# A change to a kernel

A Trainium2 kernel in Tile. Each change is traced through the code before it is run; then its result is given, and at the end why.

## The inputs

From the reference program:

~~~python
kernel_name = 'mk_decoder_postln_d2_seqx_r4_c6d460'
~~~

The reference program's inputs, by name, type and shape:

~~~text
x: float32 [4, 512, 512]
ctx_1024: float32 [4, 512, 256]
L0_attn_q_w: float32 [512, 512]
L0_attn_q_b: float32 [512]
L0_attn_k_w: float32 [512, 512]
L0_attn_k_b: float32 [512]
L0_attn_v_w: float32 [512, 512]
L0_attn_v_b: float32 [512]
L0_attn_o_w: float32 [512, 512]
L0_attn_o_b: float32 [512]
L0_xattn_in_proj_w: float32 [512, 256]
L0_xattn_conv_w: float32 [512, 1, 4]
L0_xattn_conv_b: float32 [512]
L0_xattn_x_proj_w: float32 [48, 512]
L0_xattn_dt_proj_w: float32 [512, 16]
L0_xattn_dt_proj_b: float32 [512]
L0_xattn_A_log: float32 [512, 16]
L0_xattn_D: float32 [512]
L0_ffn_w_fc: float32 [1280, 512]
L0_ffn_w_proj: float32 [512, 1280]
L1_attn_weight_qkv: float32 [768, 512]
L1_attn_weight_proj: float32 [512, 512]
L1_xattn_Wq: float32 [512, 2048]
L1_xattn_Wk: float32 [256, 2048]
L1_xattn_Wv: float32 [256, 2048]
L1_xattn_Wo: float32 [2048, 512]
L1_xattn_gq: float32 [128]
L1_xattn_gk: float32 [128]
L1_ffn_lut: float32 [16]
L1_ffn_gate_idx: int32 [1376, 512]
L1_ffn_up_idx: int32 [1376, 512]
L1_ffn_down_idx: int32 [512, 1376]
~~~

## The kernel

This version passes the check below.

~~~python
from collections import deque
from contextlib import ExitStack
import numpy as np
import concourse.bass as bass
import concourse.tile as tile
from concourse import mybir
from concourse.masks import make_identity
from concourse._compat import with_exitstack
F32 = mybir.dt.float32
F32R = mybir.dt.float32r
I32 = mybir.dt.int32
AF = mybir.ActivationFunctionType
ALU = mybir.AluOpType
AX = mybir.AxisListType
NB = 4
T = 512
D = 512
SP_QUADS = (
    (-2.321687378756357, 0.43240706918640565),
    (-1.4247363777333693, 2.702104908211726),
    (-0.0822521082478041, 3.2574703000495675),
    (1.0093577039499766, 1.1060629067889431),
)
SP_LEAD = 0.005232681294100975
FILL = dict(pre=(1, 1, 1, 1), mid=(2, 2, 1, 1), qkv=(1, 1, 0, 0), out=((1, 1), (1, 1), (0, 0), (0, 0)), rms=(1, 1, 0, 0))
F1_IN = (None, None, 0, 1)
LUT_AT = 2
MAGIC = 1597463040.0
SQ128 = 11.313708498984761
@with_exitstack
def decoder_kernel(ctx: ExitStack, tc: tile.TileContext, a: dict, out: bass.AP):
    nc = tc.nc
    V, S, G, PE, DM = nc.vector, nc.scalar, nc.gpsimd, nc.tensor, nc.sync
    def pool(name, bufs, **kw):
        return ctx.enter_context(tc.tile_pool(name=name, bufs=bufs, **kw))
    cpool = pool("c", 1)
    psa = pool("psa", 1, space=bass.MemoryType.PSUM)
    psm = pool("psm", 4, space=bass.MemoryType.PSUM)
    dram = pool("dr", 1, space=bass.MemoryType.DRAM)
    sb = pool("sb", 2)
    def mm_ps():
        return psm.tile([128, 512], F32, tag="mm", name="mmps")
    def tile2(tag, bufs, dt=F32, shape=(128, 512)):
        return sb.tile(list(shape), dt, tag=tag, name=tag, bufs=bufs)
    def tmp():
        return tile2("tmp", 5)
    ident = cpool.tile([128, 128], F32, name="ident")
    make_identity(nc, ident[:])
    ones32 = cpool.tile([128, 32], F32, name="ones32")
    V.memset(ones32[:], 1.0 / 128)
    onesN = cpool.tile([128, 128], F32, name="onesN")
    V.memset(onesN[:], 1.0)
    ones2 = cpool.tile([128, 128], F32R, name="ones2")
    V.tensor_copy(ones2[:], onesN[:])
    mask32 = cpool.tile([128, 128], F32, name="mask32")
    V.memset(mask32[:], 0.0)
    mask4 = cpool.tile([128, 4], F32, name="mask4")
    V.memset(mask4[:], 0.0)
    for j in range(4):
        V.memset(mask32[32 * j:32 * j + 32, 32 * j:32 * j + 32], 1.0)
        V.memset(mask4[32 * j:32 * j + 32, j:j + 1], 1.0)
    def cload(name, shape):
        t = cpool.tile(list(shape), F32, name="c_" + name)
        DM.dma_start(t[:], a[name])
        return t
    conv_w = cload("conv_w", (128, 4, 4))
    conv_b = cload("conv_b", (128, 4))
    dtb = cload("dt_b", (128, 4))
    Dp = cload("Dp", (128, 4))
    V.tensor_scalar(Dp[:], Dp[:], 0.5, None, ALU.mult)
    Aneg = cload("A_log", (128, 64))
    S.activation(Aneg[:], Aneg[:], AF.Exp)
    V.tensor_scalar(Aneg[:], Aneg[:], -1.0, None, ALU.mult)
    xpw = cload("x_projT", (128, 4, 128))
    bq = cload("q_b", (128, 4))
    xsc = cpool.tile([128, 1], F32, name="xsc")
    V.memset(xsc[:], 0.5)
    V.tensor_reduce(xsc[0:32, :], ident[0:32, 16:32], AX.X, ALU.add)
    V.tensor_scalar(xsc[0:32, :], xsc[0:32, :], -0.25, 0.5, ALU.mult, ALU.add)
    nbq = cpool.tile([128, 4], F32, name="nbq")
    V.tensor_scalar(nbq[:], bq[:], -1.0, None, ALU.mult)
    spc = cpool.tile([128, 4], F32, name="spc")
    for i, (qa, _) in enumerate(SP_QUADS):
        V.memset(spc[:, i:i + 1], qa)
    browt = cpool.tile([66, 512], F32R, name="browt")
    dtw = cload("dt_projT", (128, 128))
    brow = {}
    dA = []
    NDA = 2
    for i in range(NDA):
        t = cpool.tile([128, 2, 512], F32, name=f"dA{i}")
        G.memset(t[:, :, 0:1], 0.0)
        dA.append(t)
    dA_i = [0]
    gqk = cpool.tile([128, 1], F32, name="gqk")
    nguard = cpool.tile([128, 1], F32, name="nguard")
    lutb = cpool.tile([128, 16], F32, name="lutb")
    lutd = cpool.tile([128, 8], F32, name="lutd")
    def consts_brow():
        for bi, nm in enumerate(("k_b", "v_b", "o_b")):
            p0 = 32 * bi
            r0 = tmp()
            hi, lo = tile2("hh", 3, F32R), tile2("hl", 3, F32R)
            DM.dma_start(r0[0:1, :], a[nm])
            V.tensor_copy(hi[0:1, :], r0[0:1, :])
            V.tensor_tensor(lo[0:1, :], r0[0:1, :], hi[0:1, :], ALU.subtract)
            DM.dma_start(browt[p0:p0 + 1, :].bitcast(F32), hi[0:1, :].bitcast(F32))
            DM.dma_start(browt[p0 + 1:p0 + 2, :].bitcast(F32), lo[0:1, :].bitcast(F32))
            brow[nm] = (ones2[p0:p0 + 2, :], browt[p0:p0 + 2, :])
    def consts_late():
        gq = cload("gq", (128, 1))
        gk = cload("gk", (128, 1))
        V.tensor_tensor(gqk[:], gq[:], gk[:], ALU.mult)
        DM.dma_start(lutb[:], a["lut"].broadcast_to([128, 16]))
        lv = lutb[:].rearrange("p (j two) -> p j two", two=2)
        V.tensor_tensor(lutd[:], lv[:, :, 1], lv[:, :, 0], ALU.subtract)
        grow = tmp()
        DM.dma_start(grow[:, 0:128], a["gq_row"].broadcast_to([128, 128]))
        DM.dma_start(grow[:, 128:256], a["gk_row"].broadcast_to([128, 128]))
        V.tensor_tensor(grow[:, 0:128], grow[:, 0:128], grow[:, 128:256], ALU.mult)
        V.scalar_tensor_tensor(grow[:, 128:256], grow[:, 0:128], -1.0, grow[:, 0:128], ALU.mult, ALU.max)
        V.tensor_reduce(nguard[:], grow[:, 128:256], AX.X, ALU.max)
        V.tensor_scalar(nguard[:], nguard[:], -SQ128, 60.0, ALU.mult, ALU.add)
        V.tensor_scalar(nguard[:], nguard[:], 0.0, None, ALU.min)
    def dscr(name, shape, dt=F32):
        return dram.tile(list(shape), dt, name="d_" + name, tag="d_" + name)
    NCH = dict(q_w=4, k_w=4, v_w=4, o_w=4, in_w=2, wq_a=4, wkv_a=2, wp_a=4,
               Wq=16, Wk=8, Wv=8, Wo=16, gate=10, up=10, down=10)
    wsc = {k: [dscr(f"{k}{c}", (128, 2, 512)) for c in range(n)] for k, n in NCH.items()}
    wsc["gateL"] = [dscr("gateL", (128, 2, 384))]
    wsc["upL"] = [dscr("upL", (128, 2, 384))]
    wsc["downL"] = [dscr("downL", (96, 2, 512))]
    wsc["fc"] = [dscr(f"fc{c}", (128, 512)) for c in range(10)]
    wsc["pj"] = [dscr(f"pj{c}", (128, 512)) for c in range(10)]
    wsc["ctx"] = [dscr(f"ctx{c}", (128, 2, 512)) for c in range(8)]
    x1_d = [[dscr(f"x1_{b}_{k}", (128, 512)) for k in range(4)] for b in range(NB)]
    xs_d = [[dscr(f"xs_{b}_{k}", (128, 512)) for k in range(4)] for b in range(NB)]
    xo_d = [[dscr(f"xo_{b}_{k}", (128, 512)) for k in range(4)] for b in range(NB)]
    bc_d = [dscr(f"bc{b}", (32, 512)) for b in range(NB)]
    K_d = [[dscr(f"K{b}_{h}", (128, 2, 512)) for h in range(16)] for b in range(NB)]
    V_d = [[[dscr(f"V{b}_{g}_{k}", (128, 4, 129)) for k in range(4)] for g in range(4)] for b in range(NB)]
    sk_d = [[dscr(f"sk{b}_{g}", (4, 512)) for g in range(4)] for b in range(NB)]
    sq_d = [[dscr(f"sq{b}_{g}", (4, 512)) for g in range(4)] for b in range(NB)]
    rq_d = [[dscr(f"rq{b}_{g}", (4, 512)) for g in range(4)] for b in range(NB)]
    kv_d = [[dscr(f"kv{b}_{k}", (128, 256)) for k in range(4)] for b in range(NB)]
    def split_raw(src, hi, lo, p=128):
        raw = tile2("xe", 2)
        DM.dma_start(raw[:p], src)
        S.copy(hi, raw[:p])
        G.tensor_tensor(lo, raw[:p], hi, ALU.subtract)
    have = set()
    def wload(name, c, p=128, w=512, keep=True):
        t = sb.tile([128, 2, w], F32R, tag="wst", name="wst", bufs=6)
        if (name, c) in have or name in ("gate", "up", "down", "gateL", "upL", "downL"):
            DM.dma_start(t[:p].bitcast(F32), wsc[name][c])
        else:
            split_raw(a[name][c], t[:p, 0, :], t[:p, 1, :], p)
            if keep:
                G.dma_start(wsc[name][c], t[:p].bitcast(F32))
                have.add((name, c))
        return t
    tern = {}
    def tern_stats(name):
        acc = cpool.tile([128, 10], F32, name="ta_" + name)
        for c in range(10):
            raw = tile2("rb", 2)
            DM.dma_start(raw[:], a[name][c])
            S.activation(raw[:], raw[:], AF.Abs, accum_out=acc[:, c:c + 1])
        s1 = cpool.tile([128, 1], F32, name="ts_" + name)
        V.tensor_reduce(s1[:], acc[:], AX.X, ALU.add)
        ps = mm_ps()
        PE.matmul(ps[:, 0:1], onesN[:], s1[:], start=True, stop=True)
        m = cpool.tile([128, 3], F32, name="tm_" + name)
        V.tensor_scalar(m[:, 0:1], ps[:, 0:1], 1.0 / 655360.0, 1e-5, ALU.mult, ALU.max)
        V.tensor_scalar(m[:, 1:2], m[:, 0:1], 0.7, None, ALU.mult)
        V.tensor_scalar(m[:, 2:3], m[:, 1:2], -1.0, None, ALU.mult)
        tern[name] = m
    def tern_scale():
        s = cpool.tile([128, 1], F32, name="tsc")
        mf, mp = tern["fc"], tern["pj"]
        V.tensor_tensor(s[:], mf[:, 0:1], mf[:, 0:1], ALU.mult)
        V.tensor_tensor(s[:], s[:], mp[:, 0:1], ALU.mult)
        tern["all"] = s
    def tern_prep(name):
        m = tern[name]
        for c in range(10):
            for o in (0, 256):
                q = sb.tile([128, 256], F32, tag="l_leaf", name="l_leaf", bufs=4)
                lt = sb.tile([128, 256], F32, tag="l_bit", name="l_bit", bufs=4)
                raw = q[:]
                DM.dma_start(raw, a[name][c][:, o:o + 256])
                V.tensor_scalar(lt[:], raw, m[:, 2:3], None, ALU.is_lt)
                V.scalar_tensor_tensor(q[:], raw, m[:, 1:2], lt[:], ALU.is_gt, ALU.subtract)
                G.dma_start(wsc[name][c][:, o:o + 256], q[:])
    def tern_load(name, c):
        q = tile2("pt", 4, F32R)
        DM.dma_start(q[:].bitcast(F32), wsc[name][c])
        return q
    def prep_lut(name, c, p=128, w=512):
        hw = w // 2
        for o in (0, hw):
            bits = []
            for k in range(4):
                bits.append(sb.tile([128, 256], I32, tag="l_bit", name="l_bit", bufs=4))
            idx = bits[3]
            DM.dma_start(idx[:p, :hw], a[name][c][:, o:o + hw])
            for k in range(4):
                V.tensor_scalar(bits[k][:p, :hw], idx[:p, :hw], 1 << k, None, ALU.bitwise_and)
            st = []
            for j in range(8):
                t = sb.tile([128, 256], F32, tag="l_leaf", name="l_leaf", bufs=4)
                if j % 2 == 0:
                    S.activation(t[:p, :hw], bits[0][:p, :hw], AF.Identity,
                                 scale=lutd[:p, j:j + 1], bias=lutb[:p, 2 * j:2 * j + 1])
                else:
                    G.tensor_scalar(t[:p, :hw], bits[0][:p, :hw], lutd[:p, j:j + 1],
                                    lutb[:p, 2 * j:2 * j + 1], ALU.mult, ALU.add)
                cur = (t, 0)
                while st and st[-1][1] == cur[1]:
                    lo_t, lev = st.pop()
                    V.copy_predicated(lo_t[:p, :hw], bits[lev + 1][:p, :hw], cur[0][:p, :hw])
                    cur = (lo_t, lev + 1)
                st.append(cur)
            w_t = st[0][0]
            hl = sb.tile([128, 2, 256], F32R, tag="l_hl", name="l_hl", bufs=1)
            S.copy(hl[:p, 0, :hw], w_t[:p, :hw])
            G.tensor_tensor(hl[:p, 1, :hw], w_t[:p, :hw], hl[:p, 0, :hw], ALU.subtract)
            G.dma_start(wsc[name][c][:, :, o:o + hw], hl[:p, :, :hw].bitcast(F32))
    def mm3(ps, lh, ll, rh, rl, start, stop):
        PE.matmul(ps, lh, rh, start=start, stop=False)
        PE.matmul(ps, lh, rl, start=False, stop=False)
        PE.matmul(ps, ll, rh, start=False, stop=stop)
    def rsqrt(src, w, eps, post=None):
        m = sb.tile([128, 16], F32, tag="rs_m", name="rs_m", bufs=3)
        hv = sb.tile([128, 16], F32, tag="rs_h", name="rs_h", bufs=3)
        y = sb.tile([128, 16], F32, tag="rs_y", name="rs_y", bufs=4)
        t = sb.tile([128, 16], F32, tag="rs_t", name="rs_t", bufs=3)
        it = sb.tile([128, 16], I32, tag="rs_i", name="rs_i", bufs=3)
        V.tensor_scalar(m[:, :w], src, eps, None, ALU.add)
        V.tensor_scalar(hv[:, :w], m[:, :w], -0.5, None, ALU.mult)
        V.tensor_scalar(it[:, :w], m[:, :w].bitcast(I32), 1, None, ALU.logical_shift_right)
        V.tensor_scalar(y[:, :w].bitcast(I32), it[:, :w], -1.0, MAGIC, ALU.mult, ALU.add)
        for i in range(3):
            V.tensor_tensor(t[:, :w], y[:, :w], y[:, :w], ALU.mult)
            V.tensor_tensor(t[:, :w], t[:, :w], hv[:, :w], ALU.mult)
            V.scalar_tensor_tensor(y[:, :w], t[:, :w], 1.5, y[:, :w], ALU.add, ALU.mult)
        if post is not None:
            V.tensor_scalar(y[:, :w], y[:, :w], post, None, ALU.mult)
        return y
    def ln_stats(mv, k, x):
        st = sb.tile([128, 6], F32, tag="bst", name="bst", bufs=4)
        V.bn_stats(st[:], x)
        V.bn_aggr(mv[:, k, :], st[:])
    def new_mv():
        return sb.tile([128, 4, 2], F32, tag="mv", name="mv", bufs=3)
    def ln_apply(x, mv, k, r, eng):
        if eng is V:
            V.tensor_scalar(x, x, mv[:, k, 0:1], r[:, k:k + 1], ALU.subtract, ALU.mult)
        else:
            nm = sb.tile([128, 1], F32, tag="nm", name="nm", bufs=4)
            V.scalar_tensor_tensor(nm[:], mv[:, k, 0:1], -1.0, r[:, k:k + 1], ALU.mult, ALU.mult)
            if eng is S:
                S.activation(x, x, AF.Identity, scale=r[:, k:k + 1], bias=nm[:])
            else:
                G.tensor_scalar(x, x, r[:, k:k + 1], nm[:], ALU.mult, ALU.add)
    def layernorm(xr, engs=(None, None, None, None)):
        mv = new_mv()
        for tb in range(4):
            ln_stats(mv, tb, xr[:, tb, :])
        r = rsqrt(mv[:, :, 1], 4, 1e-5)
        for tb in range(4):
            ln_apply(xr[:, tb, :], mv, tb, r, engs[tb] or V)
    def ln1(x):
        mv = new_mv()
        ln_stats(mv, 0, x)
        r = rsqrt(mv[:, 0:1, 1], 1, 1e-5)
        ln_apply(x, mv, 0, r, V)
    def new_xT():
        h = sb.tile([128, 4, 512], F32R, tag="xTh", name="xTh", bufs=1)
        l = sb.tile([128, 4, 512], F32R, tag="xTl", name="xTl", bufs=1)
        return h, l
    def transpose_split(src, h, l):
        ps = mm_ps()
        for fb in range(4):
            PE.transpose(ps[:, fb * 128:(fb + 1) * 128], src[:, fb * 128:(fb + 1) * 128], ident[:])
        pv = ps[:].rearrange("p (f t) -> p f t", f=4)
        S.copy(h, pv)
        V.tensor_tensor(l, pv, h, ALU.subtract)
    def to_xT(src):
        h, l = new_xT()
        for tb in range(4):
            ts = slice(tb * 128, tb * 128 + 128)
            transpose_split(src(tb), h[:, :, ts], l[:, :, ts])
        return h, l
    def accs():
        return [psa.tile([128, 512], F32, tag=f"acc{i}", name=f"acc{i}") for i in range(4)]
    fillers = deque()
    def fill(n=1):
        for _ in range(n):
            if fillers:
                fillers.popleft()()
    ow = []
    def load_ow():
        for kb in range(4):
            if kb < 2:
                t = tile2("kt", 2, F32R, (128, 2, 512))
                hi, lo = t[:, 0, :], t[:, 1, :]
            else:
                hi, lo = tile2("qh", 2, F32R)[:], tile2("ql", 2, F32R)[:]
            split_raw(a["o_w"][kb], hi, lo)
            ow.append((hi, lo))
    def stage_A(b):
        h, l = new_xT()
        for kb in range(4):
            raw = tmp()
            DM.dma_start(raw[:], a["xT"][b, kb])
            S.copy(h[:, kb, :], raw[:])
            G.tensor_tensor(l[:, kb, :], raw[:], h[:, kb, :], ALU.subtract)
        qp = []
        for ob in range(4):
            w = wload("q_w", ob)
            ps = mm_ps()
            for kb in range(4):
                ks = slice(kb * 128, kb * 128 + 128)
                mm3(ps[:], w[:, 0, ks], w[:, 1, ks], h[:, kb, :], l[:, kb, :], kb == 0, kb == 3)
            t, e = tile2("qg", 6), tmp()
            S.activation(e[:], ps[:], AF.Relu, scale=-1.0, bias=nbq[:, ob:ob + 1])
            S.activation(e[:], e[:], AF.Exp, scale=-1.0)
            S.activation(t[:], ps[:], AF.Relu, bias=bq[:, ob:ob + 1])
            G.tensor_tensor(t[:], t[:], e[:], ALU.add)
            qp.append(t)
            yield
        kw = [wload("k_w", kb) for kb in range(4)]
        kp = []
        for tb in range(4):
            ts = slice(tb * 128, tb * 128 + 128)
            ps = mm_ps()
            PE.matmul(ps[:], *brow["k_b"], start=True, stop=False)
            for kb in range(4):
                mm3(ps[:], h[:, kb, ts], l[:, kb, ts], kw[kb][:, 0, :], kw[kb][:, 1, :], False, kb == 3)
            t, e = tile2("pt", 4), tmp()
            S.activation(e[:], ps[:], AF.Relu, scale=-1.0)
            S.activation(e[:], e[:], AF.Exp, scale=-1.0)
            V.scalar_tensor_tensor(t[:], ps[:], 0.0, e[:], ALU.max, ALU.add)
            kp.append(t)
            yield
        vw = [wload("v_w", kb) for kb in range(4)]
        vv = []
        for tb in range(4):
            ts = slice(tb * 128, tb * 128 + 128)
            ps = mm_ps()
            PE.matmul(ps[:], *brow["v_b"], start=True, stop=False)
            for kb in range(4):
                mm3(ps[:], h[:, kb, ts], l[:, kb, ts], vw[kb][:, 0, :], vw[kb][:, 1, :], False, kb == 3)
            t = tile2("sq", 4, shape=(128, 4, 129))
            S.copy(t[:, :, 0:128], ps[:].rearrange("p (g e) -> p g e", g=4))
            G.memset(t[:, :, 128:129], 1.0)
            vv.append(t)
            yield
        kvt = tile2("vh", 2, shape=(128, 4, 132))
        kvm = [kvt[:, g, :] for g in range(4)]
        for g in range(4):
            ps = mm_ps()
            gs = slice(g * 128, g * 128 + 128)
            for tb in range(4):
                PE.matmul(ps[:, 0:129], kp[tb][:, gs], vv[tb][:, g, :], start=tb == 0, stop=tb == 3)
            t = kvm[g]
            V.tensor_tensor(t[:, 0:128], ps[:, 0:128], mask32[:], ALU.mult)
            V.tensor_scalar(t[:, 128:132], mask4[:], ps[:, 128:129], None, ALU.mult)
        yield
        prev = None
        for tb in range(5):
            nxt = None
            if tb < 4:
                ts = slice(tb * 128, tb * 128 + 128)
                at = tmp()
                for hf in range(2):
                    ps = mm_ps()
                    for g2 in range(2):
                        g = 2 * hf + g2
                        PE.matmul(ps[:, g2 * 132:g2 * 132 + 132], qp[g][:, ts], kvm[g], start=True, stop=True)
                    pv = ps[:, 0:264].rearrange("p (g e) -> p g e", g=2)
                    rz = sb.tile([128, 2, 4], F32, tag="A_rz", name="A_rz", bufs=4)
                    V.tensor_scalar(rz[:], pv[:, :, 128:132], 1e-6, None, ALU.add)
                    V.reciprocal(rz[:], rz[:])
                    V.tensor_tensor(
                        at[:, hf * 256:hf * 256 + 256].rearrange("p (g h d) -> p g h d", g=2, h=4),
                        pv[:, :, 0:128].rearrange("p g (h d) -> p g h d", h=4),
                        rz[:].unsqueeze(3).broadcast_to([128, 2, 4, 32]), ALU.mult)
                nxt = (tb, at)
            if prev is not None:
                ptb, pat = prev
                ah, al = tile2("hh", 3, F32R, (128, 4, 128)), tile2("hl", 3, F32R, (128, 4, 128))
                transpose_split(pat[:], ah[:], al[:])
                xt = tile2("on", 2)
                DM.dma_start(xt[:], a["x_tok"][b][:, ptb, :])
                ps = mm_ps()
                PE.matmul(ps[:], *brow["o_b"], start=True, stop=False)
                for kb in range(4):
                    mm3(ps[:], ah[:, kb, :], al[:, kb, :], ow[kb][0], ow[kb][1], False, kb == 3)
                V.tensor_tensor(xt[:], ps[:], xt[:], ALU.add)
                ln1(xt[:])
                DM.dma_start(x1_d[b][ptb], xt[:])
            prev = nxt
            yield
    mst = {}
    def units_MP(b):
        st = {}
        def start():
            st["u"] = sb.tile([128, 4, 512], F32, tag="M_u", name="M_u", bufs=1)
            st["dt"] = sb.tile([128, 4, 512], F32, tag="M_dt", name="M_dt", bufs=1)
            st["v"] = sb.tile([128, 4, 512], F32, tag="M_v", name="M_v", bufs=1)
            mst[b] = st
        def conv(d2):
            if d2 == 0:
                start()
            u = st["u"]
            ct = [wload("ctx", 2 * b + kb) for kb in range(2)]
            w = [wload("in_w", kb) for kb in range(2)]
            for db in (2 * d2, 2 * d2 + 1):
                dsl = slice(db * 128, db * 128 + 128)
                ps = mm_ps()
                for kb in range(2):
                    mm3(ps[:], w[kb][:, 0, dsl], w[kb][:, 1, dsl], ct[kb][:, 0, :], ct[kb][:, 1, :],
                        kb == 0, kb == 1)
                pad = tile2("rms", 1, shape=(128, 516))
                G.memset(pad[:, 0:3], 0.0)
                S.copy(pad[:, 3:515], ps[:])
                c = tmp()
                V.tensor_scalar(c[:], pad[:, 0:512], conv_w[:, db, 0:1], conv_b[:, db:db + 1], ALU.mult, ALU.add)
                for j in range(1, 4):
                    V.scalar_tensor_tensor(c[:], pad[:, j:j + 512], conv_w[:, db, j:j + 1], c[:], ALU.mult, ALU.add)
                th = tmp()
                S.activation(th[:], c[:], AF.Tanh, scale=0.5)
                V.scalar_tensor_tensor(u[:, db, :], th[:], 1.0, c[:], ALU.add, ALU.mult)
        def xproj():
            u = st["u"]
            ps = mm_ps()
            for db in range(4):
                PE.matmul(ps[:], xpw[:, db, :], u[:, db, :], start=db == 0, stop=db == 3)
            xd = tile2("M_xd", 1)
            S.activation(xd[:], ps[:], AF.Identity, scale=xsc[:])
            DM.dma_start(bc_d[b][0:16, :], xd[16:32, :])
            DM.dma_start(bc_d[b][16:32, :], xd[48:64, :])
            st["xd"] = xd
        def dtp(db):
            u, dt, v, xd = st["u"], st["dt"], st["v"], st["xd"]
            dsl = slice(db * 128, db * 128 + 128)
            ps = mm_ps()
            rs = slice(32 * db, 32 * db + 16)
            PE.matmul(ps[:], dtw[rs, :], xd[rs, :], start=True, stop=True)
            e, acc = tmp(), tmp()
            S.activation(e[:], ps[:], AF.Abs, bias=dtb[:, db:db + 1])
            S.activation(e[:], e[:], AF.Exp, scale=-1.0)
            V.tensor_scalar(dt[:, db, :], ps[:], dtb[:, db:db + 1], 0.0, ALU.add, ALU.max)
            for i, (_, qb) in enumerate(SP_QUADS):
                q = tmp()
                S.activation(q[:], e[:], AF.Square, bias=spc[:, i:i + 1])
                V.scalar_tensor_tensor(acc[:], q[:], qb, e[:] if i == 0 else acc[:], ALU.add, ALU.mult)
            V.scalar_tensor_tensor(dt[:, db, :], acc[:], SP_LEAD, dt[:, db, :], ALU.mult, ALU.add)
            G.tensor_tensor(v[:, db, :], u[:, db, :], dt[:, db, :], ALU.mult)
            G.tensor_scalar(u[:, db, :], u[:, db, :], Dp[:, db:db + 1], 0.0, ALU.mult, ALU.add)
        return [lambda: conv(0), lambda: conv(1), xproj] + [lambda db=db: dtp(db) for db in range(4)]
    def stage_M(b):
        y, dt, v = mst[b]["u"], mst[b]["dt"], mst[b]["v"]
        for n2 in range(8):
            Bt = sb.tile([128, 2, 512], F32, tag="M_BC", name="M_BC", bufs=3)
            Ct = sb.tile([128, 2, 512], F32, tag="M_BC", name="M_BC", bufs=3)
            DM.dma_start(Bt[:], bc_d[b][2 * n2:2 * n2 + 2, :].rearrange("(o n) t -> o n t", o=1).broadcast_to([128, 2, 512]))
            DM.dma_start(Ct[:], bc_d[b][16 + 2 * n2:18 + 2 * n2, :].rearrange("(o n) t -> o n t", o=1).broadcast_to([128, 2, 512]))
            for db in range(4):
                da = dA[dA_i[0] % NDA]
                dA_i[0] += 1
                for j in range(2):
                    n = 2 * n2 + j
                    S.activation(da[:, j, 1:512], dt[:, db, 1:512], AF.Exp, scale=Aneg[:, db * 16 + n:db * 16 + n + 1])
                s = sb.tile([128, 2, 512], F32, tag="M_s", name="M_s", bufs=2)
                V.tensor_tensor(s[:], v[:, db:db + 1, :].broadcast_to([128, 2, 512]), Bt[:], ALU.mult)
                sf = s[:].rearrange("p n t -> p (n t)")
                V.tensor_tensor_scan(sf, da[:].rearrange("p n t -> p (n t)"), sf, 0.0, ALU.mult, ALU.add)
                V.tensor_tensor(s[:], s[:], Ct[:], ALU.mult)
                G.tensor_tensor(y[:, db, :], s[:, 0, :], y[:, db, :], ALU.add)
                G.tensor_tensor(y[:, db, :], s[:, 1, :], y[:, db, :], ALU.add)
    def stage_G(b):
        y = mst[b]["u"]
        xr = sb.tile([128, 4, 512], F32, tag="xr", name="xr", bufs=1)
        for k in range(4):
            DM.dma_start(xr[:, k, :], x1_d[b][k])
        for db in range(4):
            sg = tmp()
            S.activation(sg[:], xr[:, db, :], AF.Tanh, scale=0.5)
            V.scalar_tensor_tensor(sg[:], sg[:], 1.0, xr[:, db, :], ALU.add, ALU.mult)
            V.scalar_tensor_tensor(y[:, db, :], sg[:], 0.5, y[:, db, :], ALU.mult, ALU.mult)
        for lb in range(4):
            ps = mm_ps()
            for db in range(4):
                PE.transpose(ps[:, db * 128:db * 128 + 128], y[:, db, lb * 128:lb * 128 + 128], ident[:])
            V.tensor_tensor(xr[:, lb, :], ps[:], xr[:, lb, :], ALU.add)
        layernorm(xr, (V, S, V, G))
        return xr
    def stage_F0(xr, side):
        h, l = to_xT(lambda tb: xr[:, tb, :])
        acc = accs()
        prev = None
        for c in range(11):
            nxt = None
            if c < 10:
                w = tern_load("fc", c)
                ps = mm_ps()
                for kb in range(4):
                    ks = slice(kb * 128, kb * 128 + 128)
                    PE.matmul(ps[:], w[:, ks], h[:, kb, :], start=kb == 0, stop=False)
                    PE.matmul(ps[:], w[:, ks], l[:, kb, :], start=False, stop=kb == 3)
                r = tmp()
                S.activation(r[:], ps[:], AF.Relu)
                hh, hl = tile2("hh", 3, F32R), tile2("hl", 3, F32R)
                S.activation(hh[:], r[:], AF.Square)
                V.scalar_tensor_tensor(r[:], ps[:], 0.0, r[:], ALU.max, ALU.mult)
                V.tensor_tensor(hl[:], r[:], hh[:], ALU.subtract)
                nxt = (hh, hl, tern_load("pj", c))
            if prev is not None:
                hh, hl, wp = prev
                for tb in range(4):
                    ts = slice(tb * 128, tb * 128 + 128)
                    PE.matmul(acc[tb][:], hh[:, ts], wp[:], start=c == 1, stop=False)
                    PE.matmul(acc[tb][:], hl[:, ts], wp[:], start=False, stop=c == 10)
            prev = nxt
            if side and c >= 2:
                side.popleft()()
        while side:
            side.popleft()()
        for tb in range(4):
            V.scalar_tensor_tensor(xr[:, tb, :], acc[tb][:], tern["all"][:], xr[:, tb, :], ALU.mult, ALU.add)
        layernorm(xr, (V, S, V, G))
    def stage_L1A_qkv(b, xr):
        h, l = to_xT(lambda tb: xr[:, tb, :])
        wq = [wload("wq_a", kb) for kb in range(4)]
        wkv = [wload("wkv_a", c) for c in range(2)]
        qs = []
        for tb in range(4):
            ts = slice(tb * 128, tb * 128 + 128)
            psq = mm_ps()
            for kb in range(4):
                mm3(psq[:], h[:, kb, ts], l[:, kb, ts], wq[kb][:, 0, :], wq[kb][:, 1, :], kb == 0, kb == 3)
            psk = mm_ps()
            for kb in range(4):
                c, o = kb // 2, (kb % 2) * 256
                mm3(psk[:, 0:256], h[:, kb, ts], l[:, kb, ts], wkv[c][:, 0, o:o + 256], wkv[c][:, 1, o:o + 256],
                    kb == 0, kb == 3)
            q = tile2("pt", 4)
            S.copy(q[:], psq[:])
            if tb % 2 == 0:
                own = tile2("rb", 2, shape=(128, 2, 256))
            S.copy(own[:, tb % 2, :], psk[:, 0:256])
            if b < NB - 1:
                S.dma_start(kv_d[b][tb], own[:, tb % 2, :])
            qs.append((q, own[:, tb % 2, :]))
        return qs
    def load_kv(b, tb):
        kvs = []
        for j in range(b):
            if (tb * b + j) % 2 == 0:
                kvl[0] = tile2("qg", 6, shape=(128, 2, 256))
            t = kvl[0][:, (tb * b + j) % 2, :]
            DM.dma_start(t, kv_d[j][tb])
            kvs.append(t)
        return kvs
    kvl = [None]
    def stage_L1A_att(b, tbs, qs):
        n, m = b + 1, len(tbs)
        kvs = [load_kv(b, tb) + [qs[tb][1]] for tb in tbs]
        sc = sb.tile([128, 2, 4, 16], F32, tag="L_sc", name="L_sc", bufs=2)
        for j in range(n):
            for i, tb in enumerate(tbs):
                pr = tile2("qh", 2)
                q4 = qs[tb][0][:].rearrange("p (k r d) -> p k r d", k=4, r=4)
                kj = kvs[i][j][:, 0:128].rearrange("p (k d) -> p k d", k=4).unsqueeze(2).broadcast_to([128, 4, 4, 32])
                V.tensor_tensor(pr[:].rearrange("p (k r d) -> p k r d", k=4, r=4), q4, kj, ALU.mult)
                V.tensor_reduce(sc[:, i, j, :], pr[:].rearrange("p (h d) -> p h d", h=16), AX.X, ALU.add)
        mx = sb.tile([128, 2, 16], F32, tag="L_mx", name="L_mx", bufs=2)
        sm = sb.tile([128, 2, 16], F32, tag="L_sm", name="L_sm", bufs=2)
        def over_j(dst, op):
            if n == 1:
                V.tensor_copy(dst[:, :m, :], sc[:, :m, 0, :])
            else:
                V.tensor_tensor(dst[:, :m, :], sc[:, :m, 0, :], sc[:, :m, 1, :], op)
                for j in range(2, n):
                    V.tensor_tensor(dst[:, :m, :], dst[:, :m, :], sc[:, :m, j, :], op)
        over_j(mx, ALU.max)
        s = sc[:, :m, :n, :]
        V.tensor_tensor(s, s, mx[:, :m, :].unsqueeze(2).broadcast_to([128, m, n, 16]), ALU.subtract)
        S.activation(s, s, AF.Exp, scale=float(1.0 / np.sqrt(32.0)))
        over_j(sm, ALU.add)
        V.reciprocal(sm[:, :m, :], sm[:, :m, :])
        V.tensor_tensor(s, s, sm[:, :m, :].unsqueeze(2).broadcast_to([128, m, n, 16]), ALU.mult)
        os_ = []
        for i in range(m):
            o = tile2("on", 2)
            for j in range(n):
                dst = o if j == 0 else tile2("qh", 2)
                pj = sc[:, i, j, :].rearrange("p (k r) -> p k r", k=4).unsqueeze(3).broadcast_to([128, 4, 4, 32])
                vj = kvs[i][j][:, 128:256].rearrange("p (k d) -> p k d", k=4).unsqueeze(2).broadcast_to([128, 4, 4, 32])
                V.tensor_tensor(dst[:].rearrange("p (k r d) -> p k r d", k=4, r=4), pj, vj, ALU.mult)
                if j > 0:
                    G.tensor_tensor(o[:], dst[:], o[:], ALU.add)
            os_.append(o)
        return os_
    def stage_L1A_out(b, tbs, os_, xr):
        ohl = []
        for o in os_:
            oh, ol = tile2("hh", 3, F32R, (128, 4, 128)), tile2("hl", 3, F32R, (128, 4, 128))
            transpose_split(o[:], oh[:], ol[:])
            ohl.append((oh, ol))
        wp = [wload("wp_a", kb) for kb in range(4)]
        for tb, (oh, ol) in zip(tbs, ohl):
            ps = mm_ps()
            for kb in range(4):
                mm3(ps[:], oh[:, kb, :], ol[:, kb, :], wp[kb][:, 0, :], wp[kb][:, 1, :], kb == 0, kb == 3)
            V.tensor_tensor(xr[:, tb, :], ps[:], xr[:, tb, :], ALU.add)
    def rms_rows(sqs, dst):
        ps = mm_ps()
        for j in range(4):
            PE.matmul(ps[32 * j:32 * j + 32, :], ones32[:], sqs[j][:], start=True, stop=True)
        t = tile2("rms", 1)
        S.copy(t[:], ps[:])
        S.dma_start(dst, t[0:128:32, :])
    def unit_KV(b, g):
        ct = [wload("ctx", 2 * b + kb) for kb in range(2)]
        wk = [wload("Wk", 2 * g + kb) for kb in range(2)]
        sqs = []
        for hd in range(4):
            hs = slice(hd * 128, hd * 128 + 128)
            ps = mm_ps()
            for kb in range(2):
                mm3(ps[:], wk[kb][:, 0, hs], wk[kb][:, 1, hs], ct[kb][:, 0, :], ct[kb][:, 1, :], kb == 0, kb == 1)
            sq = tile2("sq", 4)
            S.activation(sq[:], ps[:], AF.Square)
            sqs.append(sq)
            kt = tile2("kt", 2, F32R, (128, 2, 512))
            S.copy(kt[:, 0, :], ps[:])
            V.tensor_tensor(kt[:, 1, :], ps[:], kt[:, 0, :], ALU.subtract)
            DM.dma_start(K_d[b][4 * g + hd], kt[:].bitcast(F32))
        wv = [wload("Wv", 2 * g + kb) for kb in range(2)]
        for kvb in range(4):
            ks = slice(kvb * 128, kvb * 128 + 128)
            ps = mm_ps()
            for kb in range(2):
                mm3(ps[:], ct[kb][:, 0, ks], ct[kb][:, 1, ks], wv[kb][:, 0, :], wv[kb][:, 1, :], kb == 0, kb == 1)
            t = tile2("vh", 2, shape=(128, 4, 132))[:, :, 0:129]
            S.copy(t[:, :, 0:128], ps[:].rearrange("p (g e) -> p g e", g=4))
            G.memset(t[:, :, 128:129], 1.0)
            S.dma_start(V_d[b][g][kvb], t[:])
            if kvb == 0:
                rms_rows(sqs, sk_d[b][g])
    def units_KV(b):
        return [lambda g=g: unit_KV(b, g) for g in range(4)]
    LOOK = 6
    def stage_X(b, xr, hook=None):
        for k in range(4):
            DM.dma_start(xs_d[b][k], xr[:, k, :])
        h, l = to_xT(lambda tb: xr[:, tb, :])
        acc = accs()
        qg, rks, sqs, qn = {}, {}, {}, {}
        def proj(i):
            g, hd = i // 4, i % 4
            ps = mm_ps()
            w = wload("Wq", i)
            for kb in range(4):
                ks = slice(kb * 128, kb * 128 + 128)
                mm3(ps[:], w[:, 0, ks], w[:, 1, ks], h[:, kb, :], l[:, kb, :], kb == 0, kb == 3)
            sq = tile2("sq", 4)
            S.activation(sq[:], ps[:], AF.Square)
            sqs[i] = sq
            t = tile2("qg", 6)
            S.activation(t[:], ps[:], AF.Identity, scale=gqk[:])
            qg[i] = t
            if hd == 3:
                rms_rows([sqs[4 * g + j] for j in range(4)], sq_d[b][g])
                cq = sb.tile([128, 16], F32, tag="cq", name="cq", bufs=2)
                DM.dma_start(cq[:], sq_d[b][g][:].rearrange("h (p c) -> (h p) c", c=16))
                r = rsqrt(cq[:], 16, 1e-5)
                DM.dma_start(rq_d[b][g][:].rearrange("h (p c) -> (h p) c", c=16), r[:])
                ck = sb.tile([128, 16], F32, tag="ck", name="ck", bufs=2)
                DM.dma_start(ck[:], sk_d[b][g][:].rearrange("h (k p) -> p (h k)", p=128))
                rk = sb.tile([128, 16], F32, tag="rk", name="rk", bufs=3)
                V.tensor_copy(rk[:], rsqrt(ck[:], 16, 1e-5, post=1.0 / SQ128)[:])
                rks[g] = rk
        def norm(i):
            g, hd = i // 4, i % 4
            rb = tile2("rb", 2)
            DM.dma_start(rb[:], rq_d[b][g][hd:hd + 1, :].broadcast_to([128, 512]))
            t = qg.pop(i)
            V.tensor_tensor(t[:], t[:], rb[:], ALU.mult)
            qh, ql = tile2("qh", 2, F32R), tile2("ql", 2, F32R)
            S.copy(qh[:], t[:])
            G.tensor_tensor(ql[:], t[:], qh[:], ALU.subtract)
            qn[i] = (qh, ql)
        def score(i):
            g, hd = i // 4, i % 4
            kt = tile2("kt", 2, F32R, (128, 2, 512))
            DM.dma_start(kt[:].bitcast(F32), K_d[b][i])
            qh, ql = qn.pop(i)
            pt = []
            for kvb in range(4):
                ks = slice(kvb * 128, kvb * 128 + 128)
                ps = mm_ps()
                mm3(ps[:], kt[:, 0, ks], kt[:, 1, ks], qh[:], ql[:], True, True)
                p = tile2("pt", 4)
                S.activation(p[:], ps[:], AF.Exp, scale=rks[g][:, 4 * hd + kvb:4 * hd + kvb + 1], bias=nguard[:])
                pt.append(p)
            return pt
        def pv(i, pt):
            g, hd = i // 4, i % 4
            vt = tile2("vh", 2, shape=(128, 4, 132))[:, :, 0:129]
            for k in range(4):
                DM.dma_start(vt[:, k, :], V_d[b][g][k][:, hd, :])
            on = tile2("on", 2)
            for q2 in range(2):
                ps = mm_ps()
                for j in range(2):
                    qs = slice((2 * q2 + j) * 128, (2 * q2 + j) * 128 + 128)
                    for kvb in range(4):
                        PE.matmul(ps[:, j * 129:j * 129 + 129], pt[kvb][:, qs], vt[:, kvb, :],
                                  start=kvb == 0, stop=kvb == 3)
                pv_ = ps[:, 0:258].rearrange("p (i e) -> p i e", i=2)
                rz = sb.tile([128, 2, 1], F32, tag="X_rz", name="X_rz", bufs=4)
                V.reciprocal(rz[:], pv_[:, :, 128:129])
                V.tensor_tensor(on[:, q2 * 256:q2 * 256 + 256].rearrange("p (i e) -> p i e", i=2),
                                pv_[:, :, 0:128], rz[:].broadcast_to([128, 2, 128]), ALU.mult)
            return on
        def trn(on):
            oh, ol = tile2("hh", 3, F32R, (128, 4, 128)), tile2("hl", 3, F32R, (128, 4, 128))
            transpose_split(on[:], oh[:], ol[:])
            return oh, ol
        def wo(i, o2):
            oh, ol = o2
            w = wload("Wo", i)
            for tb in range(4):
                mm3(acc[tb][:], oh[:, tb, :], ol[:, tb, :], w[:, 0, :], w[:, 1, :], i == 0, i == 15)
        for i in range(4):
            proj(i)
        fill(FILL["rms"][b])
        for i in range(4, LOOK):
            proj(i)
        norm(0)
        on = None
        for i in range(16):
            pt = score(i)
            o2 = trn(on) if i else None
            if i + LOOK < 16:
                proj(i + LOOK)
            if i + 1 < 16:
                norm(i + 1)
            if hook is not None and i == 11:
                hook()
            if i:
                wo(i - 1, o2)
            on = pv(i, pt)
        wo(15, trn(on))
        return acc
    def stage_X_end(b, acc):
        for tb in range(4):
            t = tile2("xe", 2)
            DM.dma_start(t[:], xs_d[b][tb])
            V.tensor_tensor(t[:], acc[tb][:], t[:], ALU.add)
            ln1(t[:])
            DM.dma_start(xo_d[b][tb], t[:])
    def stage_F1(b):
        def get(tb):
            t = tile2("xe", 2)
            DM.dma_start(t[:], xo_d[b][tb])
            return t[:]
        h, l = to_xT(get)
        yield
        acc = accs()
        prev = None
        for c in range(12):
            nxt = None
            if c < 11:
                last = c == 10
                m = 96 if last else 128
                sfx, cc = ("L", 0) if last else ("", c)
                pss = []
                for nm in ("gate", "up"):
                    w = wload(nm + sfx, cc, w=4 * m)
                    ps = mm_ps()
                    for kb in range(4):
                        ks = slice(kb * m, kb * m + m)
                        mm3(ps[:m, :], w[:, 0, ks], w[:, 1, ks], h[:, kb, :], l[:, kb, :], kb == 0, kb == 3)
                    pss.append(ps)
                s = tmp()
                S.activation(s[:m, :], pss[0][:m, :], AF.Tanh, scale=0.5)
                V.scalar_tensor_tensor(s[:m, :], s[:m, :], 1.0, pss[0][:m, :], ALU.add, ALU.mult)
                V.tensor_tensor(s[:m, :], s[:m, :], pss[1][:m, :], ALU.mult)
                hh, hl = tile2("hh", 3, F32R), tile2("hl", 3, F32R)
                S.copy(hh[:m, :], s[:m, :])
                V.tensor_tensor(hl[:m, :], s[:m, :], hh[:m, :], ALU.subtract)
                nxt = (hh, hl, wload("down" + sfx, cc, p=m), m)
            if prev is not None:
                hh, hl, wd, m = prev
                for tb in range(4):
                    ts = slice(tb * 128, tb * 128 + 128)
                    mm3(acc[tb][:], hh[:m, ts], hl[:m, ts], wd[:m, 0, :], wd[:m, 1, :], c == 1, c == 11)
            prev = nxt
            yield
        if b == NB - 1:
            xr = sb.tile([128, 4, 512], F32, tag="xr", name="xr", bufs=1)
            for tb in range(4):
                DM.dma_start(xr[:, tb, :], xo_d[b][tb])
            for tb in range(4):
                V.scalar_tensor_tensor(xr[:, tb, :], acc[tb][:], 0.5, xr[:, tb, :], ALU.mult, ALU.add)
            layernorm(xr, (V, S, G, V))
            ts_ = [xr[:, tb, :] for tb in range(4)]
        for tb in range(4):
            if b < NB - 1:
                t = tile2("xe", 2)
                DM.dma_start(t[:], xo_d[b][tb])
                V.scalar_tensor_tensor(t[:], acc[tb][:], 0.5, t[:], ALU.mult, ALU.add)
                ln1(t[:])
                src = t[:]
            else:
                src = ts_[tb]
            DM.dma_start(out[b * 512 + tb * 128:b * 512 + tb * 128 + 128, :], src)
    mp = deque(units_MP(0))
    consts_brow()
    gens = stage_A(0)
    for i in range(13):
        next(gens)
        if mp and i >= 1:
            mp.popleft()()
    load_ow()
    consts_late()
    tern_stats("fc")
    tern_stats("pj")
    tern_scale()
    tern_prep("fc")
    tern_prep("pj")
    for b in range(1, NB):
        nxt = stage_A(b)
        for i in range(5):
            next(gens, None)
            next(nxt)
        next(gens, None)
        for i in range(8):
            next(nxt)
        gens = nxt
    for _ in gens:
        pass
    stage_M(0)
    luts = [(nm, c, 128, 512) for c in range(10) for nm in ("gate", "up", "down")]
    luts += [("gateL", 0, 128, 384), ("upL", 0, 128, 384), ("downL", 0, 96, 512)]
    for b in range(NB):
        fillers.extend(units_KV(b))
    xr = stage_G(0)
    for b in range(NB):
        fill(FILL["pre"][b])
        stage_F0(xr, deque(units_MP(b + 1)) if b + 1 < NB else deque())
        fill(FILL["mid"][b])
        qs = stage_L1A_qkv(b, xr)
        f1 = stage_F1(F1_IN[b]) if F1_IN[b] is not None else iter(())
        fill(FILL["qkv"][b])
        if b == LUT_AT:
            for x in luts:
                prep_lut(*x)
        for _ in range(3):
            next(f1, None)
        for k, tbs in enumerate(((0, 1), (2, 3))):
            os_ = stage_L1A_att(b, tbs, qs)
            for _ in range(4):
                next(f1, None)
            stage_L1A_out(b, tbs, os_, xr)
            fill(FILL["out"][b][k])
        layernorm(xr, (V, S, V, G))
        for _ in f1:
            pass
        last = stage_F1(NB - 2) if b == NB - 1 else None
        acc = stage_X(b, xr, None if last is None else lambda: next(last))
        if b + 1 < NB:
            stage_M(b + 1)
            xr = stage_G(b + 1)
        stage_X_end(b, acc)
    f1 = stage_F1(NB - 1)
    for _ in range(11):
        next(last)
    next(f1)
    for _ in last:
        pass
    for _ in f1:
        pass
def _kmajor(wT):
    return wT.reshape(-1, 128, wT.shape[1])
def _layout(i):
    def oblk(wT, nblk):
        return wT.reshape(4, 128, nblk, 128).transpose(2, 1, 0, 3).reshape(nblk, 128, 512)
    def col4(v):
        return v.reshape(4, 128).T
    d = {}
    x = i["x"]
    d["x_tok"] = x.reshape(4, 4, 128, 512).transpose(0, 2, 1, 3)
    d["xT"] = x.transpose(0, 2, 1).reshape(4, 4, 128, 512)
    d["ctx"] = i["ctx_1024"].transpose(0, 2, 1).reshape(8, 128, 512)
    d["q_w"] = oblk(i["L0_attn_q_w"].T, 4)
    for k in "kvo":
        d[k + "_w"] = _kmajor(i[f"L0_attn_{k}_w"].T)
        d[k + "_b"] = i[f"L0_attn_{k}_b"].reshape(1, 512)
    d["q_b"] = col4(i["L0_attn_q_b"])
    d["in_w"] = _kmajor(i["L0_xattn_in_proj_w"].T)
    d["conv_w"] = i["L0_xattn_conv_w"].reshape(4, 128, 4).transpose(1, 0, 2)
    d["conv_b"] = col4(i["L0_xattn_conv_b"])
    xp, dt_ = i["L0_xattn_x_proj_w"], range(16)
    d["x_projT"] = xp[[*dt_, *range(16, 32), *dt_, *range(32, 48), *dt_, *range(32, 48), *dt_, *range(32, 48)]].T.reshape(4, 128, 128).transpose(1, 0, 2)
    d["dt_projT"] = np.zeros((4, 32, 128), np.float32)
    d["dt_projT"][:, 0:16, :] = i["L0_xattn_dt_proj_w"].reshape(4, 128, 16).transpose(0, 2, 1)
    d["dt_projT"] = d["dt_projT"].reshape(128, 128)
    d["dt_b"] = col4(i["L0_xattn_dt_proj_b"])
    d["A_log"] = i["L0_xattn_A_log"].reshape(4, 128, 16).transpose(1, 0, 2).reshape(128, 64)
    d["Dp"] = col4(i["L0_xattn_D"])
    d["fc"] = oblk(i["L0_ffn_w_fc"].T, 10)
    d["pj"] = _kmajor(i["L0_ffn_w_proj"].T)
    wqkv = i["L1_attn_weight_qkv"].reshape(4, 6, 32, 512)
    d["wq_a"] = _kmajor(wqkv[:, 0:4].reshape(512, 512).T)
    kv = np.concatenate([wqkv[:, 4].reshape(128, 512), wqkv[:, 5].reshape(128, 512)], 0).T
    d["wkv_a"] = kv.reshape(2, 2, 128, 256).transpose(0, 2, 1, 3).reshape(2, 128, 512)
    d["wp_a"] = _kmajor(i["L1_attn_weight_proj"].T)
    def grp(w):
        kb = w.shape[0] // 128
        return w.reshape(kb, 128, 4, 512).transpose(2, 0, 1, 3).reshape(4 * kb, 128, 512)
    d["Wq"] = oblk(i["L1_xattn_Wq"], 16)
    d["Wk"] = grp(i["L1_xattn_Wk"])
    d["Wv"] = grp(i["L1_xattn_Wv"])
    d["Wo"] = _kmajor(i["L1_xattn_Wo"])
    d["gq"] = i["L1_xattn_gq"].reshape(128, 1)
    d["gk"] = i["L1_xattn_gk"].reshape(128, 1)
    d["gq_row"] = i["L1_xattn_gq"].reshape(1, 128)
    d["gk_row"] = i["L1_xattn_gk"].reshape(1, 128)
    d["lut"] = i["L1_ffn_lut"].reshape(1, 16)
    for nm in ("gate", "up"):
        w = i[f"L1_ffn_{nm}_idx"].T
        d[nm] = oblk(w[:, :1280], 10)
        d[nm + "L"] = w[:, 1280:].reshape(4, 128, 96).transpose(1, 0, 2).reshape(1, 128, 384)
    w = i["L1_ffn_down_idx"].T
    d["down"] = w[:1280].reshape(10, 128, 512)
    d["downL"] = w[1280:].reshape(1, 96, 512)
    return d
def kernel(**inputs):
    import concourse.bacc as _bacc
    import concourse.tile as _tile
    from concourse.bass_utils import run_bass_kernel_spmd as _run
    arrays = {"in_" + k: np.ascontiguousarray(v)
              for k, v in _layout({k: np.asarray(v) for k, v in inputs.items()}).items()}
    nc = _bacc.Bacc("TRN2", target_bir_lowering=False, num_devices=1)
    args = {k[3:]: nc.dram_tensor(k, v.shape, mybir.dt.from_np(v.dtype), kind="ExternalInput").ap()
            for k, v in arrays.items()}
    o = nc.dram_tensor("out_0", (2048, 512), F32, kind="ExternalOutput").ap()
    with _tile.TileContext(nc) as tc:
        decoder_kernel(tc, args, o)
    r = _run(nc, [arrays], core_ids=[0])
    return np.asarray(r.results[0]["out_0"]).reshape(4, 512, 512)
~~~

## The check

Each version is built for the chip and then run in the instruction-level simulator with its race detector on. The run must end, and the outputs must be finite and agree with the reference within bounds. A version can fail by a data race, a semaphore race, a deadlock, NaN or inf, wrong values, a read of memory that it has not written, or a refusal by the build. The simulator fills memory that was never written with NaN and refuses most reads of bytes that still belong to an earlier tile. Tile gives a tile its slot at its first write; tiles of one tag take their slots in the order in which the code first writes them, while other ready work may be reordered; a deadlock over slots is found when the kernel is built.

## Change 1, to the kernel above

~~~diff
--- before.py
+++ after.py
@@ -22,7 +22,7 @@
     (1.0093577039499766, 1.1060629067889431),
 )
 SP_LEAD = 0.005232681294100975
-FILL = dict(pre=(1, 1, 1, 1), mid=(2, 2, 1, 1), qkv=(1, 1, 0, 0), out=((1, 1), (1, 1), (0, 0), (0, 0)), rms=(1, 1, 0, 0))
+FILL = dict(A=((1,), (1,), (1,)), pre=(1, 1, 1, 1), mid=(2, 2, 1, 1), qkv=(1, 0, 0, 0), out=((1, 1), (0, 0), (0, 0), (0, 0)), rms=(1, 1, 0, 0))
 F1_IN = (None, None, 0, 1)
 LUT_AT = 2
 MAGIC = 1597463040.0
@@ -303,8 +303,9 @@
     def load_ow():
         for kb in range(4):
             if kb < 2:
-                t = tile2("kt", 2, F32R, (128, 2, 512))
-                hi, lo = t[:, 0, :], t[:, 1, :]
+                if kb == 0:
+                    t = sb.tile([128, 4, 512], F32R, tag="xr", name="ow", bufs=1)
+                hi, lo = t[:, 2 * kb, :], t[:, 2 * kb + 1, :]
             else:
                 hi, lo = tile2("qh", 2, F32R)[:], tile2("ql", 2, F32R)[:]
             split_raw(a["o_w"][kb], hi, lo)
@@ -821,6 +822,8 @@
             else:
                 src = ts_[tb]
             DM.dma_start(out[b * 512 + tb * 128:b * 512 + tb * 128 + 128, :], src)
+    for b in range(NB):
+        fillers.extend(units_KV(b))
     mp = deque(units_MP(0))
     consts_brow()
     gens = stage_A(0)
@@ -843,14 +846,14 @@
         next(gens, None)
         for i in range(8):
             next(nxt)
+            if i in FILL["A"][b - 1]:
+                fill(1)
         gens = nxt
     for _ in gens:
         pass
     stage_M(0)
     luts = [(nm, c, 128, 512) for c in range(10) for nm in ("gate", "up", "down")]
     luts += [("gateL", 0, 128, 384), ("upL", 0, 128, 384), ("downL", 0, 96, 512)]
-    for b in range(NB):
-        fillers.extend(units_KV(b))
     xr = stage_G(0)
     for b in range(NB):
         fill(FILL["pre"][b])
~~~

### Trace

1. Hunks in order.
 - `FILL`: adds `A=((1,), (1,), (1,))`; `qkv` becomes `(1, 0, 0, 0)` and `out[1]` becomes `(0, 0)`.
 - `load_ow`: the blocks kb 0 and 1 move from two `kt` tiles into one F32R tile of tag `xr`, [128,4,512], bufs=1.
 - `fillers.extend(units_KV(b))` moves from after `stage_M(0)` to before `mp = deque(units_MP(0))`.
 - The eight-trip loop of the stage_A pipeline runs `fill(1)` when `i in FILL["A"][b - 1]`, so a `unit_KV` is traced inside stage_A(1), (2) and (3). It touches tags `wst`, `xe`, `sq`, `kt`, `vh`, `rms` and `mm`.

2. Does the `xr` tile collide? kb=0 fills planes 0 and 1, kb=1 fills planes 2 and 3; `t` survives from kb=0 into kb=1. Size is 4·512·4 = 8192 bytes per partition, equal to the later `xr` tile. The readers of `ow` are the output matmuls of stage_A, the last being those of stage_A(3), drained by `for _ in gens: pass`. `stage_G(0)` writes the next `xr` tile afterwards in code. The one slot passes from `ow` to `xr` in that order; nothing before stage_G needs it. Closed.

3. Why free `kt`? `unit_KV` makes four `kt` tiles with bufs=2, each released after its DMA to `K_d`. With the old `ow` holding both until stage_A(3), these would never get a slot; the move answers that. `qh` and `ql` remain held by `ow[2]` and `ow[3]`, and `unit_KV` uses neither. Closed.

4. Filler count: sixteen units remain. Units 0 to 2 go in A. Before stage_X(0): pre 1, mid 2, qkv 1, out 2, total 9 units, so batch 0's four are written before `score` reads `K_d[0]`. For b=1: pre 1, mid 2 gives 12, plus rms 1 inside stage_X(1); batch 1 needs 8. For b=2: pre 1, mid 1, rms 0 gives 15; needs 12. For b=3: pre takes the sixteenth. Closed.

5. Where inside stage_A does the fill land? The yields are four q blocks, four k blocks, four v blocks, one kv block and five output trips. The first loop makes five `next(nxt)`: q 0..3 and k tb=0. In the second loop i=0 runs k tb=1 and i=1 runs k tb=2; then `fill(1)`. Still untraced is k tb=3, whose `mm3(ps[:], h[:, kb, ts], ..., kw[kb][:, 0, :], ...)` reads all four `kw` tiles.

6. Does `wst` have room there? The tag has `bufs=6`. `kw = [wload("k_w", kb) for kb in range(4)]` holds four slots until tb=3 has read them. `ct = [wload("ctx", ...) for kb in range(2)]` takes the other two. `wk = [wload("Wk", ...) ...]` needs two more, eight in all. The `q_w` tiles went earlier and do not add to the count. Could `ct` go first? Its last readers are the K and V matmuls, and the first of those needs `wk`. So `wk[0]` can get a slot only from a `kw` tile.

7. Can k tb=3 run ahead of the stuck unit? Its matmuls write `ps = mm_ps()`, tag `mm`, traced after the unit's `mm` tiles. Tiles of one tag are first written in code order, so the tb=3 bank waits for the first write of the unit's banks. That first write is `mm3(ps[:], wk[kb][:, 0, hs], ...)`, which needs `wk`. The ring is: `wk` slot, `kw` release, k tb=3 matmul, `mm` order, K matmul, `wk`. Reordering other ready work does not open it.

8. Does the earlier interleaving meet the same count? In stage_A(0), `conv(0)` and `conv(1)` run at i=1 and i=2, after q blocks, when no `w` is held across the yield; four tiles fit. The `dtp` units that run among the k blocks load no `wst` tile. That resolves the six-slot constant.

9. Remaining tags at the fill: `sq` holds no live `vv` of the new batch, as v blocks come later; `vh` holds no new `kvt`. These close.

10. The ring of step 7 arises at b=1 on every schedule that keeps tag order, and before any output value matters. The forecast is a deadlock over `wst` slots, found while the kernel is built.

Verdict before the run: it deadlocks (chance of passing: 4 in 100).

### Result

The version deadlocked.

~~~text
DeadlockException: Deadlock detected!
Tile xe_1932 (needed by I-1933, InstDMACopy from kernel.py::148) is waiting for a slot of tag 'xe' (without tag= or offset=, a tile's tag is its name) of pool 'sb' (bufs=2); all of that tag's slots are held by xe_1868, xe_1874.
Tile xr_4033 (needed by I-4034, InstDMACopy from kernel.py::489) is waiting for a slot of tag 'xr' (without tag= or offset=, a tile's tag is its name) of pool 'sb' (bufs=1); all of that tag's slots are held by ow_1079.
Tile wst_1867 (needed by I-1870, InstTensorCopy from kernel.py::149) is waiting for a slot of tag 'wst' (without tag= or offset=, a tile's tag is its name) of pool 'sb' (bufs=6); all of that tag's slots are held by wst_1798, wst_1800, wst_1802, wst_1804, wst_1863, wst_1865.
Tile on_2369 (needed by I-2370, InstDMACopy from kernel.py::397) is waiting for a slot of tag 'on' (without tag= or offset=, a tile's tag is its name) of pool 'sb' (bufs=2); all of that tag's slots are held by on_2197, on_2283.
If the tiles on a line above must be live at the same time, raise bufs= for their tag or give some of them another tag.
  line 958, in kernel: with _tile.TileContext(nc) as tc:
~~~

## Trying a fix

Steps 5 to 7 found this: `wst_1867`, first of `wk`, waits while the four `kw` tiles (`wst_1798` to `wst_1804`) and the two `ct` tiles (`wst_1863`, `wst_1865`) fill bufs=6. All three index tuples in `A` need an index after k tb=3 and before `vw`: 2.

~~~diff
--- before.py
+++ after.py
@@ -23,5 +23,5 @@
 )
 SP_LEAD = 0.005232681294100975
-FILL = dict(A=((1,), (1,), (1,)), pre=(1, 1, 1, 1), mid=(2, 2, 1, 1), qkv=(1, 0, 0, 0), out=((1, 1), (0, 0), (0, 0), (0, 0)), rms=(1, 1, 0, 0))
+FILL = dict(A=((2,), (2,), (2,)), pre=(1, 1, 1, 1), mid=(2, 2, 1, 1), qkv=(1, 0, 0, 0), out=((1, 1), (0, 0), (0, 0), (0, 0)), rms=(1, 1, 0, 0))
 F1_IN = (None, None, 0, 1)
 LUT_AT = 2
~~~

At i=2 every `kw` reader precedes the unit, which then needs at most six `wst` tiles: two each of `ct`, `wk` and `wv`. Its four `sq` tiles come before the new `vv`, its `vh` tiles before the new `kvt`. The `ow` tile frees `xr` before `stage_G(0)`. Filler counts and space stay the same. The remaining risk is a hidden ordering or semaphore race from the earlier units. Chance of passing: 88 in 100.

The patched version passed the check.

The run bears out the cause, and the patch cures the fault. It was not run on a chip. It gives up no part of the change: each unit is only traced one k block later. "All three index tuples in `A` need an index after k tb=3 and before `vw`" is too strong: index 7, after the kv block, also leaves no `kw` or `vw` tile waiting for a reader, though no run tested it.

## Why change 1 failed

Tiles of one tag are first written in code order. That rule comes from the check's text; the message prints only the slot side and names no `mm` tile. With a slot count, it closes a ring when code suspended at a yield still has to read the slots' holders through a later tile of another tag. Before the change every `unit_KV` was traced after the stage_A generators had ended, so no `kw` tile was waiting for a reader.

On a chip. The build stops while the instructions are being ordered, so no program exists and nothing reaches a chip.

The trace in hindsight. The forecast was right. Steps 5 to 7 decided it: the position after `tb` 2, four `kw` plus two `ct`, and the `mm` order.

Step 4 is false in its running count. "b=1: pre 1, mid 2 gives 12" omits the `rms` unit inside `stage_X(0)`: 9 + 1 + 1 + 2 is 13, and 14 after the second `rms`. For b=2, "gives 15" should be 16 after pre 1 and mid 1. "pre takes the sixteenth" is therefore false; `mid` of b=2 takes it. The needs of 8 and 12 units are still met.

That `ow` is released for `xr`, step 2, is borne out only by the patched version.

To carry over. When a unit is interleaved into a generator, count at the exact yield which tiles of the shared tag the suspended code still has to read, and add what the unit needs at once. Where the sum exceeds `bufs`, check whether that reader needs a tile, of any tag, whose first write is ordered after the unit's own.
